# A change to a kernel

A Trainium2 kernel in raw Bass. Each change is traced through the code before it is run; then its result is given, and at the end why.

## The inputs

From the reference program:

~~~python
kernel_name = 'mk_adj_preln_d1_adj_r2_78daf7'
_drawn_inputs = setup_inputs
def setup_inputs(seed: int=0):
    np.random.seed(seed)
    _w = jnp.asarray
    def _rec_inputs():
        import jax
        import jax.numpy as jnp
        _gk = jax.random.key(seed)
        x = -0.0002928 + 1 * jax.random.normal(jax.random.fold_in(_gk, 1), (4096, 256), jnp.float32)
        _a = jax.random.bernoulli(jax.random.fold_in(_gk, 2), 0.000488281, (4096, 4096))
        _a = jnp.logical_or(_a, jnp.swapaxes(_a, -1, -2))
        _a = jnp.logical_or(_a, jnp.eye(4096, dtype=bool))
        adj = _a.astype(jnp.int32)
        return (x, adj)
    x, adj = _rec_inputs()
    def _L0_gnn_setup():
        import jax, jax.numpy as jnp
        import numpy as np
        N_X, N_NEIGH, D_IN, D_HID, D_OUT = (4096, 4096, 256, 32, 128)
        NEG_BIG = -9000000000000000.0
        key = jax.random.key(seed)
        ks = jax.random.split(key, 16)
        s_in = 1.0 / np.sqrt(D_IN)
        s_hid = 1.0 / np.sqrt(D_HID)
        return {'x': jax.random.normal(ks[0], (N_X, D_IN), jnp.float32), 'neigh': jax.random.normal(ks[1], (N_NEIGH, D_IN), jnp.float32), 'adj': jax.random.randint(ks[2], (N_X, N_NEIGH), 0, 2, jnp.int32), 'Wx1': jax.random.uniform(ks[3], (D_IN, D_HID), jnp.float32, -s_in, s_in), 'bx1': jnp.zeros((D_HID,), jnp.float32), 'Wx2': jax.random.uniform(ks[4], (D_HID, D_HID), jnp.float32, -s_hid, s_hid), 'bx2': jnp.zeros((D_HID,), jnp.float32), 'Wn1': jax.random.uniform(ks[5], (D_IN, D_HID), jnp.float32, -s_in, s_in), 'bn1': jnp.zeros((D_HID,), jnp.float32), 'Wn2': jax.random.uniform(ks[6], (D_HID, D_HID), jnp.float32, -s_hid, s_hid), 'bn2': jnp.zeros((D_HID,), jnp.float32), 'Wv': jax.random.uniform(ks[7], (D_IN, D_OUT), jnp.float32, -s_in, s_in), 'bv': jnp.zeros((D_OUT,), jnp.float32), 'Wfx': jax.random.uniform(ks[8], (D_IN, D_OUT), jnp.float32, -s_in, s_in), 'bfx': jnp.zeros((D_OUT,), jnp.float32)}
    _L0_gnn_all = _L0_gnn_setup()
    _L0_gnn_in = {k: v for k, v in _L0_gnn_all.items() if k in ('neigh', 'Wx1', 'bx1', 'Wx2', 'bx2', 'Wn1', 'bn1', 'Wn2', 'bn2', 'Wv', 'bv', 'Wfx', 'bfx')}
    del _L0_gnn_all
    return {'x': x, 'adj': adj, 'L0_gnn_neigh': _L0_gnn_in['neigh'], 'L0_gnn_Wx1': _L0_gnn_in['Wx1'], 'L0_gnn_bx1': _L0_gnn_in['bx1'], 'L0_gnn_Wx2': _L0_gnn_in['Wx2'], 'L0_gnn_bx2': _L0_gnn_in['bx2'], 'L0_gnn_Wn1': _L0_gnn_in['Wn1'], 'L0_gnn_bn1': _L0_gnn_in['bn1'], 'L0_gnn_Wn2': _L0_gnn_in['Wn2'], 'L0_gnn_bn2': _L0_gnn_in['bn2'], 'L0_gnn_Wv': _L0_gnn_in['Wv'], 'L0_gnn_bv': _L0_gnn_in['bv'], 'L0_gnn_Wfx': _L0_gnn_in['Wfx'], 'L0_gnn_bfx': _L0_gnn_in['bfx']}
def setup_inputs(seed=0):
    import zlib
    import numpy as np
    out = dict(_drawn_inputs(seed))
    spreads = {'L0_gnn_bx1': (0.0, 2.0),
     'L0_gnn_bx2': (0.0, 0.585),
     'L0_gnn_bn1': (0.0, 2.0),
     'L0_gnn_bn2': (0.0, 2.0),
     'L0_gnn_bv': (0.0, 0.1),
     'L0_gnn_bfx': (0.0, 0.1)}
    factors = {'L0_gnn_Wx1': 8.0, 'L0_gnn_Wx2': 8.0, 'L0_gnn_Wn1': 8.0, 'L0_gnn_Wn2': 8.0}
    for name, (base, spread) in spreads.items():
        noise = np.random.default_rng([zlib.crc32(name.encode()), seed]).standard_normal(out[name].shape)
        drawn = base * np.exp(spread * noise) if base else spread * noise
        out[name] = jnp.asarray(drawn.astype(out[name].dtype))
    for name, factor in factors.items():
        out[name] = (out[name] * factor).astype(out[name].dtype)
    return out
~~~

## The kernel

This version passes the check below. Parts that the changes do not touch are left out, as marked.

~~~python
from contextlib import ExitStack
import concourse.bass as bass
from concourse import mybir
FP32 = mybir.dt.float32
FP32R = mybir.dt.float32r
BF16 = mybir.dt.bfloat16
INT32 = mybir.dt.int32
ALU = mybir.AluOpType
ACT = mybir.ActivationFunctionType
AX = mybir.AxisListType
P = 128
N_X, N_NEIGH, D_IN, D_HID, D_OUT = 4096, 4096, 256, 32, 128
KT = D_IN // P
BANK = 512
GROUP = BANK
TILES = GROUP // P
GROUPS = N_X // GROUP
NEIGH_GROUPS = N_NEIGH // GROUP
CHUNK = 2 * BANK
CHUNKS = N_NEIGH // CHUNK
STEPS = GROUPS * TILES * CHUNKS
GSTEPS = TILES * CHUNKS
BLOCKS = N_NEIGH // P
EPS = 1e-5
MASKED = -float(2 ** 53)
SLOPE = 0.01
RISE = 99.0
LOAD = 2
ADJ_RING = 4
HI_RING = 3
MASK_RING = 3
DMA_RING = 1024
CONSTS_IN = 16 * 4, 16 * 3
B2_IN = 16 * 2
WIDE_IN = 16 * 2
EXP_LAG = CHUNKS + 1
HALF = 2 * CHUNK
HALVES = N_NEIGH // HALF
BACK_LAG = GSTEPS + 3
COPY_LAG = BACK_LAG + GSTEPS + 1
FIN_LAG = COPY_LAG
SUM_LAG = GSTEPS + EXP_LAG + 1
END = STEPS + FIN_LAG - GSTEPS + 2
X_LOAD, X_STATS, X_AGGR = -8, -7, -3
X_RSTD = (-3, -3, -2, -1)
X_NORM = (1, 1, 3, 3)
X_TURN = 6
X_FIRST = 8
X_TANH = 11
X_SECOND = 12
X_STACK = 13
X_WIDE, X_LEFT = 15, 18
X_LEFT_LOAD, X_SUM = 4, 9
X_RIGHT = 6
V_START, V_STRIDE = 1, 2
POOL_MASKS = BACK_LAG
WARM_UP = 12
NEWTON = 3
NEWTON_OPS = 2 + 4 * NEWTON
def build(nc, x, adj, neigh, wx1, bx1, wx2, bx2, wn1, bn1, wn2, bn2, wv, bv, wfx, bfx, out):
    with ExitStack() as ctx:
        def sb(name, shape, dt):
            return ctx.enter_context(nc.sbuf_tensor(name, shape, dt))
        def sem(name):
            return ctx.enter_context(nc.semaphore(name))
# ... lines 66 to 73 left out
        pt_lo = sb("pt_lo", [P, 2, GROUP], FP32R)
        agg = sb("agg", [P, GROUP], FP32)
        x_right = sb("x_right", [P, TILES, D_OUT], FP32)
        x_left = sb("x_left", [P, TILES * D_OUT], FP32)
        x_rows = sb("x_rows", [P, TILES, D_IN], FP32)
        x_rows_t = sb("x_rows_t", [P, KT, GROUP], FP32)
        w_fx = sb("w_fx", [P, KT, D_OUT], FP32)
        b_fx = sb("b_fx", [P, 1, D_OUT], FP32)
        ident = sb("ident", [P, P], FP32)
        b_v = sb("b_v", [P, 1, D_OUT], FP32)
        ident_bf16 = sb("ident_bf16", [P, P], BF16)
        top = sb("top", [P, 2, CHUNKS], FP32)
        neg_top = sb("neg_top", [P, 2, 1], FP32)
        sums = sb("sums", [P, 2, TILES, HALVES], FP32)
        row_sum = sb("row_sum", [P, TILES], FP32)
        inv_sum = sb("inv_sum", [P, 2, TILES], FP32)
        w1_x = sb("w1_x", [P, KT, D_HID], FP32)
        w2_x = sb("w2_x", [D_HID, P], FP32)
        b1 = sb("b1", [P, 2], FP32)
        b2 = sb("b2", [P, 2], FP32)
        stats = sb("stats", [P, TILES, 6], FP32)
        mean_var = sb("mean_var", [P, TILES, 2], FP32)
        var_eps = sb("var_eps", [P, TILES], FP32)
        factor = sb("factor", [P, TILES], FP32)
        rstd = sb("rstd", [P, TILES], FP32)
        def scratch(buffer, start, *shape):
            n = 1
            for s in shape:
                n *= s
            ap = scores[:, buffer, start:start + n]
            names = " ".join(f"d{i}" for i in range(len(shape)))
            sizes = {f"d{i}": s for i, s in enumerate(shape)}
            return ap.rearrange(f"p ({names}) -> p {names}", **sizes)
        rows = scratch(4, 0, 2, TILES, D_IN)
        hidden = scratch(4, 2048, 2, GROUP)
        w1_n = scratch(4, 3072, KT, P)
        w2_n = scratch(4, 3328, D_HID)
        x_ahead = scratch(5, 3072, TILES, D_IN)
        w_v = scratch(5, 0, KT, D_OUT)
        hidden_stack = pt_hi[:, 0:2, :]
        w2_stack = pt_lo[:, 0, 0:P]
        rows_t = scores[:, 6:8, :].rearrange("p a (g n) -> p (a g) n", n=KT * GROUP)
        ps = ctx.enter_context(nc.psum_tensor("ps_scores", [P, 2, CHUNK], FP32))
        pt = ctx.enter_context(nc.psum_tensor("ps_turned", [P, 2, BANK], FP32))
        pa = ctx.enter_context(nc.psum_tensor("ps_product", [P, 2, BANK], FP32))
        ps_hidden, ps_value = pa[:, 0, :], pt
        ps_att = [ps[:, 1, BANK:CHUNK], pa[:, 1, :]]
        consts_in, b2_in = [sem("consts_in_neigh"), sem("consts_in_x")], sem("b2_in")
        wide_in = [sem("wide_in_neigh"), sem("wide_in_x")]
        rows_in = [sem("rows_in0"), sem("rows_in1")]
        made = sem("made")
        fills = sem("fills")
        turned = sem("turned")
        turned_out = sem("turned_out")
        first_done = sem("first_done")
        hidden_done = sem("hidden_done")
        hidden_hi, hidden_lo = sem("hidden_hi"), sem("hidden_lo")
        w2_hi, w2_done = sem("w2_hi"), sem("w2_done")
        wide_done = sem("wide_done")
        second_done = sem("second_done")
        att_hi, att_out = sem("att_hi"), sem("att_out")
        v_hi_done, v_lo_done = sem("v_hi_done"), sem("v_lo_done")
        stats_done, aggr_done = sem("stats_done"), sem("aggr_done")
        joined, pool_joined = sem("joined"), sem("pool_joined")
        newton = sem("newton")
        x_rows_in, x_ahead_in = sem("x_rows_in"), sem("x_ahead_in")
        x_left_in = sem("x_left_in")
        x_summed = sem("x_summed")
        x_normed = sem("x_normed")
        x_turned, x_turned_out = sem("x_turned"), sem("x_turned_out")
        x_first, x_hidden = sem("x_first"), sem("x_hidden")
        x_second, x_att_hi, x_att = sem("x_second"), sem("x_att_hi"), sem("x_att")
        x_wide, left_done, left_out = sem("x_wide"), sem("left_done"), sem("left_out")
        adj_ready = [sem(f"adj_ready{i}") for i in range(ADJ_RING // LOAD)]
        mask_done = sem("mask_done")
        scored = sem("scored")
        risen = sem("risen")
        masked = sem("masked")
        leaked = sem("leaked")
        top_done = sem("top_done")
        exp_done = sem("exp_done")
        block_turned = sem("block_turned")
        hi_done, lo_done = sem("hi_done"), sem("lo_done")
        block_used = sem("block_used")
# ... lines 158 to 164 left out
        def wait(engine, semaphore, value):
            if value > 0:
                engine.wait_ge(semaphore, value)
        def x_due(s, stage):
            e = (s - stage) // GSTEPS + 1
            return e if (s - stage) % GSTEPS == 0 and 1 <= e < GROUPS else 0
        def x_bank(e):
            return pa[:, (e + 1) % 2, :] if e else ps[:, 1, 0:BANK]
        def value_due(s):
            v = (s - V_START) // V_STRIDE
            return v if (s - V_START) % V_STRIDE == 0 and 0 <= v < NEIGH_GROUPS else None
        def right_due(s):
            b = s - FIN_LAG - X_RIGHT
            return b // GSTEPS + 1 if b >= 0 and b % GSTEPS == 0 and b // GSTEPS < GROUPS - 1 else None
        def chunk_of(s):
            return s // GSTEPS % 2, s // CHUNKS % TILES, s % CHUNKS
        def v_halves(v, half):
            return half[:, v * TILES:(v + 1) * TILES, :].rearrange("p t d -> p (t d)")
        @block.sync
        def _(sp):
# ... lines 185 to 187 left out
            def load_neigh(e):
                par = e % 2
                sp.dma_start(rows[:, par], neigh_tiles[:, bass.ds(e * TILES, TILES), :]).then_inc(rows_in[par], 16)
            def load_x_rows(e):
                sp.dma_start(x_rows[:, :, :], x_tiles[:, bass.ds(e * TILES, TILES), :]).then_inc(x_rows_in, 16)
            def load_x_left(g):
                sp.dma_start(x_left.rearrange("p (t d) -> p t d", d=D_OUT),
                             x_tiles[:, bass.ds(g * TILES, TILES), 0:D_OUT]).then_inc(x_left_in, 16)
            def load_x_right(g):
                sp.dma_start(x_right[:, :, :],
                             x_tiles[:, bass.ds(g * TILES, TILES), D_OUT:2 * D_OUT]).then_inc(x_right_in, 16)
            load_neigh(0)
            for k in range(KT):
                sp.dma_start(w1_n[:, k].rearrange("p (r h) -> p r h", h=D_HID),
                             wn1[k * P:(k + 1) * P, :].rearrange("p (r h) -> p r h", r=1).to_broadcast(
                                 [P, P // D_HID, D_HID])).then_inc(consts_in[0], 16)
            sp.dma_start(b1[:, 0:1], bn1.rearrange("(r p a) -> r p a", r=1, a=1).to_broadcast(
                [P // D_HID, D_HID, 1])).then_inc(consts_in[0], 16)
            load_neigh(1)
            load_x_rows(0)
            sp.dma_start(w2_n, wn2.rearrange("(r p) h -> r p h", r=1).to_broadcast(
                [P // D_HID, D_HID, D_HID])).then_inc(consts_in[0], 16)
            sp.dma_start(w1_x[:, :, :], wx1.rearrange("(k p) h -> p k h", p=P)).then_inc(consts_in[1], 16)
            sp.dma_start(b1[0:D_HID, 1:2], bx1.rearrange("(p a) -> p a", a=1)).then_inc(consts_in[1], 16)
            sp.dma_start(w2_x.rearrange("p (r h) -> p r h", h=D_HID),
                         wx2.rearrange("p (a h) -> p a h", a=1).to_broadcast([D_HID, P // D_HID, D_HID])).then_inc(
                consts_in[1], 16)
            sp.dma_start(x_ahead, x_tiles[:, TILES:2 * TILES, :]).then_inc(x_ahead_in, 16)
            for side, c in enumerate((bn2, bx2)):
                sp.dma_start(b2[:, side:side + 1],
                             c.rearrange("(r p a) -> r p a", r=1, a=1).to_broadcast([P // D_HID, D_HID, 1])).then_inc(
                    b2_in, 16)
            for e in range(2, NEIGH_GROUPS):
                sp.wait_ge(turned, KT * (e - 1))
                load_neigh(e)
            for side, w, b, w_in, b_in in ((1, w_fx, b_fx, wfx, bfx), (0, w_v, b_v, wv, bv)):
                sp.dma_start(w[:, :, :], w_in.rearrange("(k p) d -> p k d", p=P)).then_inc(wide_in[side], 16)
                sp.dma_start(b[:, :, :], b_in.rearrange("(a b d) -> a b d", a=1, b=1).to_broadcast([P, 1, D_OUT])
                             ).then_inc(wide_in[side], 16)
            load_x_left(0)
            load_x_right(0)
            sp.wait_ge(x_turned, KT)
            load_x_rows(1)
            def store_left(e):
                sp.wait_ge(left_done, e + 1)
                sp.dma_start(out_tiles[:, bass.ds(e * TILES, TILES), 0:D_OUT],
                             x_left.rearrange("p (t d) -> p t d", d=D_OUT)).then_inc(left_out, 16)
            def step(s):
                if e := x_due(s, X_LOAD):
                    sp.wait_ge(x_turned, KT * e)
                    load_x_rows(e)
                if s == 3:
                    store_left(0)
                if e := x_due(s, X_LEFT):
                    store_left(e)
                if e := x_due(s, X_LEFT_LOAD):
                    sp.wait_ge(left_out, 16 * e)
                    load_x_left(e)
                if (s - FIN_LAG - 2) % GSTEPS == 0 and s >= FIN_LAG + 2:
                    g0 = (s - FIN_LAG - 2) // GSTEPS
                    g = g0
                    sp.wait_ge(right_done, g + 1)
                    sp.dma_start(out_tiles[:, bass.ds(g * TILES, TILES), D_OUT:2 * D_OUT],
                                 x_right[:, :, :]).then_inc(right_out, 16)
                    if g0 < GROUPS - 1:
                        sp.wait_ge(right_out, 16 * (g + 1))
                        load_x_right(g + 1)
            for s in range(END):
                step(s)
            sp.wait_ge(right_done, GROUPS)
            sp.dma_start(out_tiles[:, (GROUPS - 1) * TILES:GROUPS * TILES, D_OUT:2 * D_OUT],
                         x_right[:, :, :]).then_inc(right_out, 16)
            sp.wait_ge(left_out, 16 * GROUPS)
            sp.wait_ge(right_out, 16 * GROUPS)
        @block.gpsimd
        def _(pool):
            pool.memset(ident[:, :], 0.0).then_inc(fills, 1)
            pool.memset(ident_bf16[:, :], 0.0).then_inc(fills, 1)
            pool.wait_ge(fills, 2)
            pool.affine_select(out=ident[:, :], in_=ident[:, :], compare_op=ALU.not_equal, fill=1.0,
                               base=0, pattern=[[-1, P]], channel_multiplier=1).then_inc(made, 1)
            pool.affine_select(out=ident_bf16[:, :], in_=ident_bf16[:, :], compare_op=ALU.not_equal, fill=1.0,
                               base=0, pattern=[[-1, P]], channel_multiplier=1).then_inc(made, 1)
            def left_sum(e, h):
                pool.wait_ge(x_left_in, 16 * (e + 1))
                half = x_left.rearrange("p (t d) -> p t d", d=D_OUT)[:, h * TILES // 2:(h + 1) * TILES // 2]
                pool.tensor_tensor(half, half, b_fx[:, :, :].to_broadcast([P, TILES // 2, D_OUT]), ALU.add).then_inc(
                    x_summed, 1)
            def right_sum(g, h):
                pool.wait_ge(x_right_in, 16 * (g + 1))
                half = x_right[:, h * TILES // 2:(h + 1) * TILES // 2, :]
                pool.tensor_tensor(half, half, b_v[:, :, :].to_broadcast([P, TILES // 2, D_OUT]), ALU.add).then_inc(
                    right_summed, 1)
            def rstd_of(e, i):
                done = NEWTON_OPS * e
                if i == 0:
# ... lines 284 to 290 left out
                    pool.tensor_scalar(rstd.bitcast(INT32)[:, :], var_eps.bitcast(INT32)[:, :], -0.5,
                                       float(0x5f3759df), ALU.mult, ALU.add).then_inc(newton, 1)
                else:
                    done = done + 2 + 4 * (i - 1)
                    pool.wait_ge(newton, done)
# ... lines 296 to 305 left out
            def load_adj(n, tile):
                i, c = n % ADJ_RING, n % CHUNKS
                pool.dma_start(adj_in[:, i:i + LOAD, :].rearrange("p a n -> p (a n)"),
                               adj[bass.ds(tile * P, P), c * CHUNK:(c + LOAD) * CHUNK]).then_inc(
                    adj_ready[i // LOAD], 16)
# ... lines 311 to 320 left out
            def step(s):
                if POOL_MASKS <= s < STEPS:
                    parity, tile, c = chunk_of(s)
                    pool.wait_ge(risen, s + 1)
                    half = scores[:, parity * TILES + tile, c * CHUNK + BANK:(c + 1) * CHUNK]
                    pool.tensor_tensor(half, half, mask[:, s % MASK_RING, BANK:CHUNK], ALU.add).then_inc(masked, 1)
                n = s - LOAD + 2 + ADJ_RING
                if n % LOAD == 0 and ADJ_RING <= n < STEPS:
                    pool.wait_ge(mask_done, n - ADJ_RING + LOAD)
                    load_adj(n, n // CHUNKS)
                for i in range(2):
                    if e := x_due(s, X_SUM + i):
                        left_sum(e, i)
                for i in range(2):
                    if (g := right_due(s - i)) is not None:
                        right_sum(g, i)
                for i in range(NEWTON + 1):
                    if e := x_due(s, X_RSTD[i]):
                        rstd_of(e, i)
# ... lines 340 to 342 left out
        def _(act):
            def turned_copy(q):
                for k in range(KT):
                    act.wait_ge(turned, KT * q + k + 1)
                    act.activation(rows_t[:, bass.ds(q, 1), k * GROUP:(k + 1) * GROUP].rearrange("p a n -> p (a n)"),
                                   pt[:, k], ACT.Copy).then_inc(turned_out, 1)
            def neigh_step(e):
                q = e
                par = e % 2
                if e == NEIGH_GROUPS - 2:
                    x_tanh(0, x_bank(0))
                if e < NEIGH_GROUPS - 1:
                    turned_copy(q + 1)
                act.wait_ge(first_done, q + 1)
                wait(act, hidden_lo, q - 1)
                act.activation(hidden[:, par], ps_hidden, ACT.Tanh, bias=b1[:, 0:1]).then_inc(hidden_done, 1)
                act.wait_ge(hidden_done, q + 1)
                wait(act, second_done, q - 1)
                act.activation(hidden_stack[:, par], hidden[:, par], ACT.Copy).then_inc(hidden_hi, 1)
                if e == 1:
                    act.wait_ge(consts_in[1], CONSTS_IN[1])
                    for k in range(KT):
                        x_turned_copy(0, k, ps[:, 1 - k, 0:BANK])
            def x_turned_copy(e, k, bank):
                act.wait_ge(x_turned, KT * e + k + 1)
                if k == 0:
                    wait(act, x_wide, e)
                act.activation(x_rows_t[:, k, :], bank, ACT.Relu).then_inc(x_turned_out, 1)
            def x_tanh(e, bank):
                act.wait_ge(x_first, e + 1)
                wait(act, agg_turned, e - 2)
                act.activation(agg[0:D_HID, :], bank[0:D_HID, :], ACT.Tanh, bias=b1[0:D_HID, 1:2]).then_inc(x_hidden, 1)
            turned_copy(0)
            act.wait_ge(consts_in[0], CONSTS_IN[0])
            for e in range(NEIGH_GROUPS):
                neigh_step(e)
            def hi(s, u):
                b = s - BACK_LAG
                if not 0 <= b < STEPS:
                    return
                j = 2 * b + u
                act.wait_ge(block_turned, j + 1)
                if b == 0:
                    act.wait_ge(second_done, NEIGH_GROUPS)
                if 2 * b + u >= HI_RING:
                    act.wait_ge(block_used, j - HI_RING + 1)
                act.activation(pt_hi[:, (2 * b + u) % HI_RING], pt[:, u], ACT.Copy).then_inc(hi_done, 1)
            def aggregate(s):
                b = s - COPY_LAG
                if b >= 0 and b % GSTEPS == 0 and b // GSTEPS < GROUPS:
                    g = b // GSTEPS
                    act.wait_ge(block_used, (g + 1) * BLOCKS)
                    wait(act, agg_turned, g)
                    act.wait_ge(x_second, min(GROUPS, g + 3))
                    act.activation(agg[:, :], pa[:, g % 2], ACT.Copy).then_inc(agg_out, 1)
            def rise(s):
                if s >= STEPS:
                    return
                parity, tile, c = chunk_of(s)
                act.wait_ge(scored, s + 1)
                if s == GSTEPS:
                    act.wait_ge(second_done, NEIGH_GROUPS)
                if s == GSTEPS + CHUNKS:
                    act.wait_ge(v_lo_done, NEIGH_GROUPS)
                if tile == 0 and s >= 2 * GSTEPS:
                    act.wait_ge(block_turned, (s // GSTEPS - 2) * BLOCKS + (c + 1) * BLOCKS // CHUNKS)
                act.activation(scores[:, parity * TILES + tile, c * CHUNK:(c + 1) * CHUNK], ps[:, s % 2],
                               ACT.Relu, scale=RISE).then_inc(risen, 1)
            def power(s):
                e = s - EXP_LAG
                if 0 <= e < STEPS and e % 2 == 0:
                    parity, tile, c = chunk_of(e)
                    if c == 0:
                        act.wait_ge(top_done, e // CHUNKS + 1)
                        if tile == 0 and e >= 2 * GSTEPS:
                            act.wait_ge(sums_done, e // GSTEPS - 1)
                    cols = scores[:, parity * TILES + tile, c * CHUNK:c * CHUNK + HALF]
                    act.activation(cols, cols, ACT.Exp, bias=neg_top[:, tile % 2, :],
                                   accum_out=sums[:, parity, tile, c // 2:c // 2 + 1]).then_inc(exp_done, 1)
            def side(s):
                if value_due(s - 1) is not None:
                    v = value_due(s - 1)
                    act.wait_ge(wide_done, v + 1)
                    act.activation(v_halves(v, v_hi), ps_value[:, v % 2], ACT.Copy).then_inc(v_hi_done, 1)
                for k in range(KT):
                    if e := x_due(s, X_TURN + k):
                        x_turned_copy(e, k, x_bank(e))
                if e := x_due(s, X_TANH):
                    x_tanh(e, x_bank(e))
            def step(s):
                hi(s, 0)
                aggregate(s)
                rise(s)
                hi(s, 1)
                power(s)
                side(s)
            for s in range(END):
                step(s)
        @block.vector
        def _(dve):
            def x_stats(e, i, rows_of_x=x_rows):
                if rows_of_x is x_rows:
                    dve.wait_ge(x_rows_in, 16 * (e + 1))
                else:
                    dve.wait_ge(x_ahead_in, 16)
                wait(dve, aggr_done, e)
                dve.bn_stats(stats[:, i, :], rows_of_x[:, i, :]).then_inc(stats_done, 1)
            def x_aggr(e):
                dve.wait_ge(stats_done, TILES * (e + 1))
                wait(dve, x_normed, TILES * e)
                wait(dve, newton, NEWTON_OPS * e)
                dve.sem_inc(joined, 1)
                for i in range(TILES):
                    last = dve.bn_aggr(mean_var[:, i, :], stats[:, i, :])
                last.then_inc(aggr_done, 1)
            def att_high(par, q):
                dve.wait_ge(second_done, q + 1)
                dve.tensor_scalar(neib[:, bass.ds(q * GROUP, GROUP)], ps_att[par], b2[:, 0:1], None,
                                  ALU.add).then_inc(att_hi, 1)
            def att_low(par, q):
                dve.wait_ge(att_hi, q + 1)
                for p in (D_HID, 3 * D_HID):
                    part = neib[p:p + D_HID, bass.ds(q * GROUP, GROUP)]
                    last = dve.scalar_tensor_tensor(part, ps_att[par][p:p + D_HID, :], b2[p:p + D_HID, 0:1],
                                                    part.bitcast(FP32), ALU.add, ALU.subtract)
                last.then_inc(att_out, 1)
            def neigh_step(e):
                q = e
                par = e % 2
                if e == 1:
                    for i in range(TILES):
                        x_normalise(0, i)
                    x_aggr(1)
                if e == NEIGH_GROUPS - 1:
                    x_stack_high(0, 0, x_bank(0))
                    x_stack_low(0, 0, x_bank(0))
                if e == NEIGH_GROUPS - 1:
                    for n in range(2):
                        mask_of(n)
                first = e == 0
                if not first:
                    att_high(1 - par, q - 1)
                dve.wait_ge(hidden_hi, q + 1)
                low = hidden_stack[P // 2:P, par]
                dve.tensor_tensor(low, hidden[P // 2:P, par], low.bitcast(FP32), ALU.subtract).then_inc(hidden_lo, 1)
                if not first:
                    att_low(1 - par, q - 1)
            def x_normalise(e, i):
                dve.wait_ge(x_rows_in, 16 * (e + 1))
                dve.wait_ge(newton, NEWTON_OPS * (e + 1))
                dve.tensor_scalar(x_rows[:, i, :], x_rows[:, i, :], mean_var[:, i, 0:1],
                                  rstd[:, i:i + 1], ALU.subtract, ALU.mult).then_inc(x_normed, 1)
            def x_stack_high(e, par, bank):
                dve.wait_ge(x_second, e + 1)
                wait(dve, scored, GSTEPS * (e - 1))
                dve.tensor_scalar(xs[:, par, :], bank, b2[:, 1:2], None, ALU.add).then_inc(x_att_hi, 1)
            def x_stack_low(e, par, bank):
                dve.wait_ge(x_att_hi, e + 1)
                low = xs[P // 2:P, par, :]
                dve.scalar_tensor_tensor(low, bank[P // 2:P, :], b2[P // 2:P, 1:2], low.bitcast(FP32),
                                         ALU.add, ALU.subtract).then_inc(x_att, 1)
            def x_left_out(e, bank):
                dve.wait_ge(x_summed, 2 * (e + 1))
                dve.wait_ge(x_wide, e + 1)
                dve.tensor_tensor(x_left[:, :], bank, x_left[:, :], ALU.add).then_inc(left_done, 1)
            def value_low(v):
                dve.wait_ge(v_hi_done, v + 1)
                dve.tensor_tensor(v_halves(v, v_lo), ps_value[:, v % 2], v_halves(v, v_hi).bitcast(FP32),
                                  ALU.subtract).then_inc(v_lo_done, 1)
            for i in range(TILES):
                x_stats(0, i)
            x_aggr(0)
            dve.wait_ge(consts_in[0], CONSTS_IN[0])
            w2_wide = w2_stack.rearrange("p (c h) -> p c h", h=D_HID)
            w2_copies = w2_n.rearrange("p (c h) -> p c h", c=1).to_broadcast([P, P // D_HID, D_HID])
            dve.tensor_copy(w2_wide, w2_copies).then_inc(w2_hi, 1)
            dve.wait_ge(w2_hi, 1)
            for p in (D_HID, 3 * D_HID):
                part = w2_wide[p:p + D_HID]
                last = dve.tensor_tensor(part, w2_copies[p:p + D_HID], part.bitcast(FP32), ALU.subtract)
            last.then_inc(w2_done, 1)
            for i in range(TILES):
                x_stats(1, i, x_ahead)
            dve.wait_ge(b2_in, B2_IN)
            def mask_of(n):
                k = n
                dve.wait_ge(adj_ready[n % ADJ_RING // LOAD], 16 * (n // ADJ_RING + 1))
                if n >= MASK_RING:
                    dve.wait_ge(scored, n - MASK_RING + 1)
                if n - MASK_RING >= POOL_MASKS:
                    dve.wait_ge(masked, n - MASK_RING + 1 - POOL_MASKS)
                dve.tensor_scalar(mask[:, n % MASK_RING, :], adj_in[:, n % ADJ_RING, :], 0.0, MASKED, ALU.is_le,
                                  ALU.mult).then_inc(mask_done, 1)
            def lo(s, u):
                b = s - BACK_LAG
                if not 0 <= b < STEPS:
                    return
                j = 2 * b + u
                dve.wait_ge(hi_done, j + 1)
                if b == 0:
                    dve.wait_ge(second_done, NEIGH_GROUPS)
                if 2 * b + u >= 2:
                    dve.wait_ge(block_used, j - 1)
                dve.tensor_tensor(pt_lo[:, u], pt[:, u], pt_hi[:, (2 * b + u) % HI_RING].bitcast(FP32),
                                  ALU.subtract).then_inc(lo_done, 1)
            def leak(s):
                n = s - 1
                if not 0 <= n < STEPS:
                    return
                parity, tile, c = chunk_of(n)
                cols = scores[:, parity * TILES + tile, c * CHUNK:(c + 1) * CHUNK]
                dve.wait_ge(risen, n + 1)
                if n >= POOL_MASKS:
                    dve.wait_ge(masked, n + 1 - POOL_MASKS)
                if c:
                    dve.wait_ge(leaked, n)
                start = top[:, tile % 2, c - 1:c] if c else -3.0e38
                if c == 0 and n >= 2 * CHUNKS:
                    dve.wait_ge(top_done, n // CHUNKS - 1)
                dve.sem_inc(joined, 1)
                dve.tensor_tensor_reduce(cols, ps[:, n % 2], cols, SLOPE, start, ALU.add, ALU.max,
                                         top[:, tile % 2, c:c + 1]).then_inc(leaked, 1)
            def negate(s):
                n = s - 1
                if not 0 <= n < STEPS or n % CHUNKS != CHUNKS - 1:
                    return
                dve.wait_ge(leaked, n + 1)
                if n >= 2 * CHUNKS:
                    dve.wait_ge(exp_done, (n // CHUNKS - 1) * HALVES)
                dve.tensor_scalar(neg_top[:, n // CHUNKS % 2, :], top[:, n // CHUNKS % 2, CHUNKS - 1:CHUNKS],
                                  -1.0, None, ALU.mult).then_inc(top_done, 1)
            def neigh_rest(s):
                if value_due(s - 2) is not None:
                    value_low(value_due(s - 2))
                if s == 1:
                    att_high(1, NEIGH_GROUPS - 1)
                    att_low(1, NEIGH_GROUPS - 1)
            def x_work(s):
                for i in range(TILES):
                    if e := x_due(s, X_STATS + i):
                        x_stats(e, i)
                    if e := x_due(s, X_NORM[i]):
                        x_normalise(e, i)
                if e := x_due(s, X_AGGR):
                    x_aggr(e)
                if e := x_due(s, X_STACK):
                    x_stack_high(e, e % 2, x_bank(e))
                if e := x_due(s, X_STACK + 1):
                    x_stack_low(e, e % 2, x_bank(e))
                if s == 1:
                    x_left_out(0, pa[:, 0, :])
                if e := x_due(s, X_LEFT):
                    x_left_out(e, x_bank(e))
            def close(s):
                b = s - SUM_LAG
                if b >= 0 and b % GSTEPS == 0 and b // GSTEPS < GROUPS:
                    g = b // GSTEPS
                    parity = g % 2
                    dve.wait_ge(exp_done, (g + 1) * TILES * HALVES)
                    if b:
                        dve.wait_ge(sums_done, g)
                    dve.reduce_sum(row_sum[:, :], sums[:, parity], axis=AX.X).then_inc(row_sum_done, 1)
                    dve.wait_ge(row_sum_done, g + 1)
                    if b:
                        dve.wait_ge(right_done, g)
                    dve.reciprocal(inv_sum[:, parity, :], row_sum[:, :]).then_inc(sums_done, 1)
                b = s - FIN_LAG
                if b >= 0 and b % GSTEPS < 2 and b // GSTEPS < GROUPS:
                    g = b // GSTEPS
                    parity = g % 2
                    if b % GSTEPS == 0:
                        dve.wait_ge(agg_turned, g + 1)
                        dve.wait_ge(sums_done, g + 1)
                        dve.wait_ge(right_summed, 2 * (g + 1))
                    for i in range(b % GSTEPS * TILES // 2, (b % GSTEPS + 1) * TILES // 2):
                        last = dve.scalar_tensor_tensor(
                            x_right[:, i, :], pa[:, parity, i * P:(i + 1) * P], inv_sum[:, parity, i:i + 1],
                            x_right[:, i, :], ALU.mult, ALU.add)
                    if b % GSTEPS == 1:
                        last.then_inc(right_done, 1)
            def step(s):
                if s < POOL_MASKS:
                    mask_of(s + 2)
                leak(s)
                lo(s, 0)
                lo(s, 1)
                if POOL_MASKS <= s < STEPS - 2:
                    mask_of(s + 2)
                neigh_rest(s)
                negate(s)
                x_work(s)
                close(s)
            for e in range(NEIGH_GROUPS):
                neigh_step(e)
            for s in range(END):
                step(s)
        @block.tensor
        def _(pe):
            def turn_rows(q, e):
                par = e % 2
                pe.wait_ge(rows_in[par], 16 * (e // 2 + 1))
                for k in range(KT):
                    wait(pe, turned_out, KT * (q - 1) + k + 1)
                    for i in range(TILES):
                        last = pe.transpose(pt[:, k, i * P:(i + 1) * P], rows[:, par, i, k * P:(k + 1) * P],
                                            ident[:, :])
                    last.then_inc(turned, 1)
            def second_layer(par, q):
                pe.wait_ge(hidden_lo, q + 1)
                wait(pe, att_out, q - 1)
                pe.matmul(ps_att[par], w2_stack, hidden_stack[:, par], start=True, stop=True).then_inc(second_done, 1)
            def neigh_step(e):
                q = e
                par = e % 2
                if e == NEIGH_GROUPS - 2:
                    for i in range(2 * KT):
                        x_first_layer(0, i, x_bank(0))
                if e < NEIGH_GROUPS - 1:
                    turn_rows(q + 1, e + 1)
                pe.wait_ge(turned_out, KT * (q + 1))
                wait(pe, hidden_done, q)
                for k in range(KT):
                    last = pe.matmul(ps_hidden, w1_n[:, k, :],
                                     rows_t[:, bass.ds(q, 1), k * GROUP:(k + 1) * GROUP].rearrange("p a n -> p (a n)"),
                                     start=k == 0, stop=k == KT - 1)
                last.then_inc(first_done, 1)
                if e == 1:
                    pe.wait_ge(w2_done, 1)
                if e > 0:
                    second_layer(1 - par, q - 1)
                if e == 1:
                    pe.wait_ge(consts_in[1], CONSTS_IN[1])
                    for k in range(KT):
                        x_turn(0, k, ps[:, 1 - k, 0:BANK])
                if e == NEIGH_GROUPS - 2:
                    for h in range(2):
                        x_second_layer(0, h, x_bank(0))
            def value_layer(v, h):
                if h == 0:
                    if v == 0:
                        pe.wait_ge(wide_in[0], WIDE_IN)
                    if v < 2:
                        pe.wait_ge(turned_out, KT * NEIGH_GROUPS)
                    else:
                        pe.wait_ge(v_lo_done, v - 1)
                for i in range(h * TILES // 2, (h + 1) * TILES // 2):
                    for k in range(KT):
                        last = pe.matmul(ps_value[:, v % 2, i * D_OUT:(i + 1) * D_OUT],
                                         rows_t[:, v, k * GROUP + i * P:k * GROUP + (i + 1) * P],
                                         w_v[:, k, :], start=k == 0, stop=k == KT - 1)
                if h == 1:
                    last.then_inc(wide_done, 1)
            def x_turn(e, k, bank):
                if k == 0:
                    wait(pe, left_done, e)
                    pe.wait_ge(x_normed, TILES * (e + 1))
                    wait(pe, right_done, e - 2)
                elif e:
                    pe.wait_ge(x_turned_out, KT * e + k)
                for i in range(TILES):
                    last = pe.transpose(bank[:, i * P:(i + 1) * P], x_rows[:, i, k * P:(k + 1) * P], ident[:, :])
                last.then_inc(x_turned, 1)
            def x_first_layer(e, i, bank):
                h, k = i // KT, i % KT
                half = slice(h * BANK // 2, (h + 1) * BANK // 2)
                pe.wait_ge(x_turned_out, KT * (e + 1))
                last = pe.matmul(bank[0:D_HID, half], w1_x[:, k, :], x_rows_t[:, k, half],
                                 start=k == 0, stop=k == KT - 1)
                if i == 2 * KT - 1:
                    last.then_inc(x_first, 1)
            def x_second_layer(e, h, bank):
                half = slice(h * BANK // 2, (h + 1) * BANK // 2)
                pe.wait_ge(x_hidden, e + 1)
                last = pe.matmul(bank[:, half], w2_x[:, :], agg[0:D_HID, half], start=True, stop=True)
                if h:
                    last.then_inc(x_second, 1)
            def x_wide_layer(e, tiles, bank):
                pe.wait_ge(x_att, e + 1)
                for i in tiles:
                    for k in range(KT):
                        last = pe.matmul(bank[:, i * D_OUT:(i + 1) * D_OUT], x_rows_t[:, k, i * P:(i + 1) * P],
                                         w_fx[:, k, :], start=k == 0, stop=k == KT - 1)
                if i == TILES - 1:
                    last.then_inc(x_wide, 1)
            pe.wait_ge(made, 2)
            for _ in range(WARM_UP):
                pe.transpose(pa[:, 1, 0:P], ident[:, :], ident[:, :])
            turn_rows(0, 0)
            pe.wait_ge(consts_in[0], CONSTS_IN[0])
            for e in range(NEIGH_GROUPS):
                neigh_step(e)
            def score(s, h):
                if s >= STEPS:
                    return
                k = s
                parity, tile, c = chunk_of(s)
                if h == 0:
                    pe.wait_ge(mask_done, k + 1)
                    if s >= 2:
                        pe.wait_ge(leaked, k - 1)
                    if s < CHUNKS:
                        pe.wait_ge(att_out, NEIGH_GROUPS - 1 if s == 1 else (s + 1) * CHUNK // GROUP)
                    if tile == 0 and c == 0:
                        pe.wait_ge(x_att, s // GSTEPS + 1)
                half = slice(h * BANK, (h + 1) * BANK)
                on_pool = h == 1 and s >= POOL_MASKS
                if not on_pool:
                    pe.matmul(ps[:, s % 2, half], ident_bf16[:, :], mask[:, s % MASK_RING, half], start=True, stop=False)
                last = pe.matmul(ps[:, s % 2, half], xs[:, parity, tile * P:(tile + 1) * P],
                                 neib[:, c * CHUNK + h * BANK:c * CHUNK + (h + 1) * BANK], start=on_pool, stop=True)
                if h == 1:
                    last.then_inc(scored, 1)
            def turn(s, u):
                b = s - BACK_LAG
                if not 0 <= b < STEPS:
                    return
                parity = b // GSTEPS % 2
                n = 2 * (b % GSTEPS) + u
                j = 2 * b + u
                per_half = BLOCKS // HALVES
                if n % per_half == 0:
                    pe.wait_ge(exp_done, ((b // GSTEPS + 1) * TILES - 1) * HALVES + n // per_half + 1
                              )
                if b == 0 and u == 0:
                    pe.wait_ge(v_lo_done, NEIGH_GROUPS)
                if 2 * b + u >= 2:
                    pe.wait_ge(lo_done, j - 1)
                for i in range(TILES):
                    last = pe.transpose(pt[:, u, i * P:(i + 1) * P],
                                        scores[:, parity * TILES + i, n * P:(n + 1) * P], ident[:, :])
                last.then_inc(block_turned, 1)
            def product(s, u):
                b2_ = 2 * (s - BACK_LAG) + u
                if not 0 <= b2_ < 2 * STEPS:
                    return
                j = b2_
                n = b2_ % BLOCKS
                parity = b2_ // BLOCKS % 2
                pe.wait_ge(lo_done, j + 1)
                if n == 0:
                    g = b2_ // BLOCKS
                    wait(pe, right_done, g - 1)
                    pe.wait_ge(left_done, min(GROUPS, g + 2))
                acc = pa[:, parity, :]
                pe.matmul(acc, v_hi[:, n, :], pt_hi[:, b2_ % HI_RING, :], start=n == 0, stop=False)
                pe.matmul(acc, v_lo[:, n, :], pt_hi[:, b2_ % HI_RING, :], start=False, stop=False)
                pe.matmul(acc, v_hi[:, n, :], pt_lo[:, b2_ % 2, :], start=False, stop=n == BLOCKS - 1).then_inc(
                    block_used, 1)
            def agg_turn(s):
                b = s - FIN_LAG
                if b >= 0 and b % GSTEPS == 0 and b // GSTEPS < GROUPS:
                    g = b // GSTEPS
                    pe.wait_ge(agg_out, g + 1)
                    for i in range(TILES):
                        last = pe.transpose(pa[:, g % 2, i * P:(i + 1) * P], agg[:, i * P:(i + 1) * P], ident[:, :])
                    last.then_inc(agg_turned, 1)
            def side(s):
                if s == 0:
                    second_layer(1, NEIGH_GROUPS - 1)
                    pe.wait_ge(hidden_done, NEIGH_GROUPS)
                    pe.wait_ge(wide_in[1], WIDE_IN)
                    x_wide_layer(0, range(TILES), pa[:, 0, :])
                for i in range(2):
                    if e := x_due(s, X_TURN + i):
                        x_turn(e, i, x_bank(e))
                    if e := x_due(s, X_SECOND + i):
                        x_second_layer(e, i, x_bank(e))
                for i in range(2 * KT):
                    if e := x_due(s, X_FIRST + i):
                        x_first_layer(e, i, x_bank(e))
                for i in range(TILES):
                    if e := x_due(s, X_WIDE + i):
                        x_wide_layer(e, [i], x_bank(e))
                for h in range(2):
                    if value_due(s - h) is not None:
                        value_layer(value_due(s - h), h)
            def step(s):
                turn(s, 0)
                score(s, 0)
                score(s, 1)
                product(s, -2)
                turn(s, 1)
                product(s, -1)
                agg_turn(s)
                side(s)
            for s in range(END):
                step(s)
INPUTS = ["x", "adj", "L0_gnn_neigh", "L0_gnn_Wx1", "L0_gnn_bx1", "L0_gnn_Wx2", "L0_gnn_bx2", "L0_gnn_Wn1",
          "L0_gnn_bn1", "L0_gnn_Wn2", "L0_gnn_bn2", "L0_gnn_Wv", "L0_gnn_bv", "L0_gnn_Wfx", "L0_gnn_bfx"]
def kernel(**inputs):
    import numpy as np
    import concourse.bacc as bacc
    from concourse.bass_utils import run_bass_kernel_spmd
    nc = bacc.Bacc("TRN2", target_bir_lowering=False, num_devices=1, dynamic_dma_scratch_size=DMA_RING)
    arrays, args = {}, []
    for name in INPUTS:
        a = np.ascontiguousarray(inputs[name])
        arrays[f"in_{name}"] = a
        args.append(nc.dram_tensor(f"in_{name}", a.shape, mybir.dt.from_np(a.dtype), kind="ExternalInput").ap())
    out = nc.dram_tensor("out_h", (N_X, 2 * D_OUT), FP32, kind="ExternalOutput").ap()
# ... lines 843 to 845 left out
~~~

## The check

Each version is built for the chip and then run in the instruction-level simulator with its race detector on. The run must end, and the outputs must be finite and agree with the reference within bounds. A version can fail by a data race, a semaphore race, a deadlock, NaN or inf, wrong values, a read of memory that it has not written, or a refusal by the build. The simulator fills memory that was never written with NaN and refuses most reads of bytes that still belong to an earlier tile.

## Change 1, to the kernel above

~~~diff
--- before.py
+++ after.py
@@ -30,7 +30,7 @@
 HI_RING = 3
 MASK_RING = 3
 DMA_RING = 1024
-CONSTS_IN = 16 * 4, 16 * 3
+CONSTS_IN = 16 * 4, 16 * 6
 B2_IN = 16 * 2
 WIDE_IN = 16 * 2
 EXP_LAG = CHUNKS + 1
@@ -88,7 +88,7 @@
         row_sum = sb("row_sum", [P, TILES], FP32)
         inv_sum = sb("inv_sum", [P, 2, TILES], FP32)
         w1_x = sb("w1_x", [P, KT, D_HID], FP32)
-        w2_x = sb("w2_x", [D_HID, P], FP32)
+        w2_x = sb("w2_x", [P, 2, P], FP32)
         b1 = sb("b1", [P, 2], FP32)
         b2 = sb("b2", [P, 2], FP32)
         stats = sb("stats", [P, TILES, 6], FP32)
@@ -122,7 +122,7 @@
         wide_in = [sem("wide_in_neigh"), sem("wide_in_x")]
         rows_in = [sem("rows_in0"), sem("rows_in1")]
         made = sem("made")
-        fills = sem("fills")
+        fills, cleared = sem("fills"), sem("cleared")
         turned = sem("turned")
         turned_out = sem("turned_out")
         first_done = sem("first_done")
@@ -142,6 +142,7 @@
         x_normed = sem("x_normed")
         x_turned, x_turned_out = sem("x_turned"), sem("x_turned_out")
         x_first, x_hidden = sem("x_first"), sem("x_hidden")
+        x_second_half = sem("x_second_half")
         x_second, x_att_hi, x_att = sem("x_second"), sem("x_att_hi"), sem("x_att")
         x_wide, left_done, left_out = sem("x_wide"), sem("left_done"), sem("left_out")
         adj_ready = [sem(f"adj_ready{i}") for i in range(ADJ_RING // LOAD)]
@@ -208,10 +209,13 @@
             sp.dma_start(w2_n, wn2.rearrange("(r p) h -> r p h", r=1).to_broadcast(
                 [P // D_HID, D_HID, D_HID])).then_inc(consts_in[0], 16)
             sp.dma_start(w1_x[:, :, :], wx1.rearrange("(k p) h -> p k h", p=P)).then_inc(consts_in[1], 16)
-            sp.dma_start(b1[0:D_HID, 1:2], bx1.rearrange("(p a) -> p a", a=1)).then_inc(consts_in[1], 16)
-            sp.dma_start(w2_x.rearrange("p (r h) -> p r h", h=D_HID),
-                         wx2.rearrange("p (a h) -> p a h", a=1).to_broadcast([D_HID, P // D_HID, D_HID])).then_inc(
-                consts_in[1], 16)
+            sp.dma_start(b1[:, 1:2], bx1.rearrange("(r p a) -> r p a", r=1, a=1).to_broadcast(
+                [P // D_HID, D_HID, 1])).then_inc(consts_in[1], 16)
+            sp.wait_ge(cleared, 1)
+            for j in range(TILES):
+                sp.dma_start(w2_x[j * D_HID:(j + 1) * D_HID, j % 2, :].rearrange("p (r h) -> p r h", h=D_HID),
+                             wx2.rearrange("p (a h) -> p a h", a=1).to_broadcast(
+                                 [D_HID, P // D_HID, D_HID])).then_inc(consts_in[1], 16)
             sp.dma_start(x_ahead, x_tiles[:, TILES:2 * TILES, :]).then_inc(x_ahead_in, 16)
             for side, c in enumerate((bn2, bx2)):
                 sp.dma_start(b2[:, side:side + 1],
@@ -268,6 +272,7 @@
                                base=0, pattern=[[-1, P]], channel_multiplier=1).then_inc(made, 1)
             pool.affine_select(out=ident_bf16[:, :], in_=ident_bf16[:, :], compare_op=ALU.not_equal, fill=1.0,
                                base=0, pattern=[[-1, P]], channel_multiplier=1).then_inc(made, 1)
+            pool.memset(w2_x[:, :, :], 0.0).then_inc(cleared, 1)
             def left_sum(e, h):
                 pool.wait_ge(x_left_in, 16 * (e + 1))
                 half = x_left.rearrange("p (t d) -> p t d", d=D_OUT)[:, h * TILES // 2:(h + 1) * TILES // 2]
@@ -371,7 +376,7 @@
             def x_tanh(e, bank):
                 act.wait_ge(x_first, e + 1)
                 wait(act, agg_turned, e - 2)
-                act.activation(agg[0:D_HID, :], bank[0:D_HID, :], ACT.Tanh, bias=b1[0:D_HID, 1:2]).then_inc(x_hidden, 1)
+                act.activation(agg[:, 0:P], bank[:, 0:P], ACT.Tanh, bias=b1[:, 1:2]).then_inc(x_hidden, 1)
             turned_copy(0)
             act.wait_ge(consts_in[0], CONSTS_IN[0])
             for e in range(NEIGH_GROUPS):
@@ -430,8 +435,8 @@
                 if e := x_due(s, X_TANH):
                     x_tanh(e, x_bank(e))
             def step(s):
+                aggregate(s)
                 hi(s, 0)
-                aggregate(s)
                 rise(s)
                 hi(s, 1)
                 power(s)
@@ -625,13 +630,13 @@
                     mask_of(s + 2)
                 leak(s)
                 lo(s, 0)
+                negate(s)
+                close(s)
+                x_work(s)
                 lo(s, 1)
                 if POOL_MASKS <= s < STEPS - 2:
                     mask_of(s + 2)
                 neigh_rest(s)
-                negate(s)
-                x_work(s)
-                close(s)
             for e in range(NEIGH_GROUPS):
                 neigh_step(e)
             for s in range(END):
@@ -655,8 +660,7 @@
                 q = e
                 par = e % 2
                 if e == NEIGH_GROUPS - 2:
-                    for i in range(2 * KT):
-                        x_first_layer(0, i, x_bank(0))
+                    x_first_layer(0, x_bank(0))
                 if e < NEIGH_GROUPS - 1:
                     turn_rows(q + 1, e + 1)
                 pe.wait_ge(turned_out, KT * (q + 1))
@@ -668,6 +672,8 @@
                 last.then_inc(first_done, 1)
                 if e == 1:
                     pe.wait_ge(w2_done, 1)
+                if e == NEIGH_GROUPS - 2:
+                    x_second_layer(0, 0, x_bank(0))
                 if e > 0:
                     second_layer(1 - par, q - 1)
                 if e == 1:
@@ -675,8 +681,7 @@
                     for k in range(KT):
                         x_turn(0, k, ps[:, 1 - k, 0:BANK])
                 if e == NEIGH_GROUPS - 2:
-                    for h in range(2):
-                        x_second_layer(0, h, x_bank(0))
+                    x_second_layer(0, 1, x_bank(0))
             def value_layer(v, h):
                 if h == 0:
                     if v == 0:
@@ -702,20 +707,22 @@
                 for i in range(TILES):
                     last = pe.transpose(bank[:, i * P:(i + 1) * P], x_rows[:, i, k * P:(k + 1) * P], ident[:, :])
                 last.then_inc(x_turned, 1)
-            def x_first_layer(e, i, bank):
-                h, k = i // KT, i % KT
-                half = slice(h * BANK // 2, (h + 1) * BANK // 2)
+            def x_first_layer(e, bank):
                 pe.wait_ge(x_turned_out, KT * (e + 1))
-                last = pe.matmul(bank[0:D_HID, half], w1_x[:, k, :], x_rows_t[:, k, half],
-                                 start=k == 0, stop=k == KT - 1)
-                if i == 2 * KT - 1:
-                    last.then_inc(x_first, 1)
+                for k in range(KT):
+                    for i in range(TILES):
+                        last = pe.matmul(bank[i * D_HID:(i + 1) * D_HID, 0:P], w1_x[:, k, :],
+                                         x_rows_t[:, k, i * P:(i + 1) * P], start=k == 0, stop=k == KT - 1)
+                last.then_inc(x_first, 1)
             def x_second_layer(e, h, bank):
-                half = slice(h * BANK // 2, (h + 1) * BANK // 2)
                 pe.wait_ge(x_hidden, e + 1)
-                last = pe.matmul(bank[:, half], w2_x[:, :], agg[0:D_HID, half], start=True, stop=True)
                 if h:
-                    last.then_inc(x_second, 1)
+                    pe.wait_ge(x_second_half, e + 1)
+                rows_of = slice(h * P // 2, (h + 1) * P // 2)
+                for i in range(2):
+                    last = pe.matmul(bank[:, (2 * h + i) * P:(2 * h + i + 1) * P], w2_x[rows_of, i, :],
+                                     agg[rows_of, 0:P], start=True, stop=True)
+                last.then_inc(x_second if h else x_second_half, 1)
             def x_wide_layer(e, tiles, bank):
                 pe.wait_ge(x_att, e + 1)
                 for i in tiles:
@@ -807,9 +814,8 @@
                         x_turn(e, i, x_bank(e))
                     if e := x_due(s, X_SECOND + i):
                         x_second_layer(e, i, x_bank(e))
-                for i in range(2 * KT):
-                    if e := x_due(s, X_FIRST + i):
-                        x_first_layer(e, i, x_bank(e))
+                if e := x_due(s, X_FIRST):
+                    x_first_layer(e, x_bank(e))
                 for i in range(TILES):
                     if e := x_due(s, X_WIDE + i):
                         x_wide_layer(e, [i], x_bank(e))
@@ -817,9 +823,9 @@
                     if value_due(s - h) is not None:
                         value_layer(value_due(s - h), h)
             def step(s):
-                turn(s, 0)
                 score(s, 0)
                 score(s, 1)
+                turn(s, 0)
                 product(s, -2)
                 turn(s, 1)
                 product(s, -1)
~~~

### Trace

1. The diff in order.
 - `CONSTS_IN[1]` 48 → 96.
 - `w2_x` [32,128] → [128,2,128]. New semaphores `cleared` and `x_second_half`.
 - SP: `b1[:, 1:2]` filled on 128 partitions; `wait_ge(cleared, 1)`; four loads into `w2_x`.
 - Pool: memset of `w2_x`.
 - ACT: `x_tanh` handles [128, 0:128]; `aggregate` ahead of `hi(s, 0)`.
 - DVE step: `negate`, `close`, `x_work` ahead of `lo(s, 1)`, `mask_of` and `neigh_rest`.
 - PE: `x_first_layer` in four column tiles; `x_second_layer` with K=64; `x_second_layer(0, 0, ...)` earlier in `neigh_step`; `score` ahead of `turn(s, 0)`.

2. Constants. Increments of `consts_in[1]`: `w1_x` 1, `b1` 1, `w2_x` 4, so 6 × 16 = 96. PE and ACT wait only for the full 96 at e == 1, so no partial count is taken. The `b1` column is filled by the broadcast form already used for column 0, giving 4 × 32 partitions.

3. Who writes `w2_x`? Pool memsets all 256 fp32 per partition, then increments `cleared`; SP waits for it before the four DMAs. Pool waits only on `fills`, its own, so SP cannot hang. Block j lands at partitions 32j..32j+31, slot j % 2; the rest stays zero. The growth is 512 B per partition. Lines 66 to 73 are left out, so the SBUF total cannot be formed; the growth is small.

4. First layer values. Tile i writes `bank[32i:32i+32, 0:128]`, for k = 0 then 1, with k outermost. Does the start of tile 1 erase tile 0's bits before k = 1? The Trainium skill's PSUM page puts the zero region at bank × written 32-partition quadrant; each tile owns one quadrant, so sums survive. All tiles have K=128, hence one row tile; different column tiles may share a bank. Start partition 96 is among the column positions that the skill's TensorE page allows. `x_first` rides on the last matmul, and matmuls complete in program order.

5. Second layer values. h=0: rows 0:64. Slot 0 holds Wx2 at rows 0–31 and zero at 32–63, giving tile 0 in columns 0:128; slot 1 gives tile 1. h=1: rows 64:128 give tiles 2 and 3 in columns 256:512. All 512 columns are written and each matmul is complete in itself, so clearing bits hurts nothing. `agg` rows that meet zeros are finite tanh results, all 128 written.

6. Row tiles in one bank. h=0 runs at row 0 and h=1 at row 64, into the same bank: the pairing that the PSUM page says software must order. `pe.wait_ge(x_second_half, e + 1)` stands before h=1, and its increment is on the last h=0 matmul. The earlier K=128 writes are ordered through `x_first` → tanh → `x_hidden`. The next writers of the bank come after `x_att`: `x_wide_layer` waits for it, and `score(0)` waits for `x_att` 1 before score(1) reuses `ps[:, 1]`. Closed.

7. e = 0 in the neighbour phase. At PE step 6, `x_first_layer(0)` precedes `turn_rows(7, 7)`. ACT step 6 begins with `x_tanh(0)`, which needs only `x_first` 1, then copies for q = 7. PE then reaches h=0 with `x_hidden` 1. `second_layer(1, 5)` goes to `pa[:, 1]`, another bank; h=1 follows. No cycle.

8. `agg` reuse. May tanh e overwrite what x_second(e−1) reads? `x_turn(e)` waits `left_done` e, which follows x_wide, x_att and x_second of e−1, so no. Against aggregates: tanh(3) at step 43 waits `agg_turned` 1, and aggregate(1) at step 52 waits `x_second` 4. `x_second` is on h=1, issued after h=0 has finished. The full-height columns are covered by these same waits.

9. `aggregate` first. GSTEPS = 16, BACK_LAG = 19, COPY_LAG = FIN_LAG = 36. At s = 36 it needs `block_used` 32; block 31 is product(35, −1), needing lo j = 31 from DVE step 34, whose hi was ACT step 34. `x_second` 3 comes at PE step 29. The last, g = 7 at s = 148, has block 255 at PE step 147. Nothing needs hi(36, 0).

10. DVE order: can `close(36)` stall on `agg_turned` 1 while PE needs lo(36, 1)? PE step 36: turn u=0 needs `lo_done` 33, turn u=1 needs 34, products 32 and 33 need 33 and 34. These are lo(35, 0) and lo(35, 1). score(36) needs `mask_done` 37 from DVE step 34 and `leaked` 35 from step 35. So agg_turn(36) is reachable. lo(36, 0), ahead of `close`, needs hi(36, 0) and `block_used` 33, both available by then.

11. `x_work` before lo(s, 1). At s = 29, `x_stack_high(2)` waits `x_second` 3 from PE side(29). PE step 29 needs `lo_done` at most 20, which is lo(28, 1). At s = 34 `x_left_out(2)` waits side(34), again needing only step 33's lo. x_stats at s = 9..12 waits on a load that needs `x_turned` from PE step 7. `negate(36)` needs `exp_done` 14, from power(31).

12. s = 1: `x_left_out(0)` now precedes `att_high(1, 7)`. It waits `x_wide` 1 from PE side(0), which needs `hidden_lo` 8, `att_out` 6 and `x_att` 1, all from the neighbour phase. Score(3) first needs `att_out` 8. `x_normalise(1)` waits a load behind `x_turned` 2. Pool's `rstd_of` is partly left out, as are its first sums; the printed lines show no dependence on att 7.

13. PE order: score(s) before turn(s, 0). score(16g) waits `x_att` g+1 from DVE step 16g−2. `rise(35)` needs `block_turned` 32, turned at PE step 34. turn(19, 0) still waits `exp_done` 7 and `v_lo_done` 8, from steps 17 and earlier. No wait was removed.

14. Weighing. The riskiest new access is the two row tiles writing one bank, closed by `x_second_half`; next are the full-height tanh over `agg`, closed by `agg_turned` and `x_second`, and the column tile at partition 96, which the skill allows. Reordered waits all reach back to earlier steps. The forecast is a pass, with leftover doubt about build checks on operands and space.

Verdict before the run: it passes the check (chance of passing: 84 in 100).

### Result

The version passed the check.

## Why change 1 passed

A near version failed with a data race:

~~~text
PsumBankConflict: PSUM bank conflict (core 0): PE WRITE(ps_scores) and the earlier PE WRITE(ps_scores) both use PSUM bank 2, partitions 0-31, and nothing orders them: the earlier instruction is PE instruction #113 and engine PE is only synchronized with PE instructions through #101. PSUM collision: two Tensor Engine matmuls from different row tiles (stationary operands at SBUF partitions 0 and 64, tiling mode 64x128) write the same PSUM bank quadrant (partitions 0-127 and 0-127) without ordering. The PE array runs different row tiles of one tiling mode concurrently; on trn2 this is NRT error 1004 (PSUM_COLLISION) at 4 or more fp32 columns per matmul and silently wrong sums at 1-2 columns.
[cut]
~~~

From that version to this one:

~~~diff
--- before.py
+++ after.py
@@ -143,4 +143,5 @@
         x_turned, x_turned_out = sem("x_turned"), sem("x_turned_out")
         x_first, x_hidden = sem("x_first"), sem("x_hidden")
+        x_second_half = sem("x_second_half")
         x_second, x_att_hi, x_att = sem("x_second"), sem("x_att_hi"), sem("x_att")
         x_wide, left_done, left_out = sem("x_wide"), sem("left_done"), sem("left_out")
@@ -716,10 +717,11 @@
             def x_second_layer(e, h, bank):
                 pe.wait_ge(x_hidden, e + 1)
+                if h:
+                    pe.wait_ge(x_second_half, e + 1)
                 rows_of = slice(h * P // 2, (h + 1) * P // 2)
                 for i in range(2):
                     last = pe.matmul(bank[:, (2 * h + i) * P:(2 * h + i + 1) * P], w2_x[rows_of, i, :],
                                      agg[rows_of, 0:P], start=True, stop=True)
-                if h:
-                    last.then_inc(x_second, 1)
+                last.then_inc(x_second if h else x_second_half, 1)
             def x_wide_layer(e, tiles, bank):
                 pe.wait_ge(x_att, e + 1)
~~~

The weakest place is `x_second_layer`. With `rows_of` = 0:64 for h=0 and 64:128 for h=1, the two halves are different row tiles of the array, and both write the same `bank`. The kernel before the change read `w2_x[:, :]` and `agg[0:D_HID, half]` for both halves, so one row tile held them.

The deciding rule is in the skill's PSUM page and in the message: matmuls from different row tiles of one tiling mode may not write one bank quadrant unordered. Queue order on PE is not enough.

The order now comes from `pe.wait_ge(x_second_half, e + 1)` before h=1, with the increment on the last h=0 matmul by `last.then_inc(x_second if h else x_second_half, 1)`. The near version lacked both lines and incremented only `x_second`, after h=1. Its message names stationary operands at partitions 0 and 64, mode 64x128, in bank 2 of `ps_scores`. That fits `x_bank(0)`, `ps[:, 1, 0:BANK]`, so the pair is likely h=0 and h=1 of e = 0.

The four column tiles of `x_first_layer` do not meet this rule: each contracts over all 128 partitions and owns one quadrant. `x_hidden` orders them before the second layer.

The trace in hindsight. The forecast was right. Step 6 decided it: it named the two row tiles in one bank and the wait that orders them, which is the near version's fault. Recounted, one sentence is false: step 14 says that the reordered waits all reach back to earlier steps, while steps 10 and 11 show waits on PE work of the same step, `close(36)` on `agg_turn(36)` and `x_stack_high(2)` on `side(29)`. They are safe because that PE work needs `lo` only from earlier steps. Step 3 could not form the SBUF total because lines are left out, and step 12 left Pool's first sums and `rstd_of` partly open; the accepted build and the completed run settle both doubts for this version. Step 14's doubt about operand checks, the column tile at partition 96 among them, is settled for the build and simulator only; no chip run is shown.

To carry over. When a matmul's contraction is split over partition ranges such as 0:64 and 64:128 and both parts write one PSUM bank quadrant, check for a semaphore wait or an explicit drain between the parts even though both are on PE.
